# Semaphore thresholds around the last batch's softmax denominators, divided context and first output-projection banks

A Trainium2 kernel in raw Bass, reviewed for correctness before it was run.

## The reference

~~~python
import numpy as np
import jax
import jax.numpy as jnp
def _softmax(x, axis=-1):
    return jax.nn.softmax(x, axis=axis)
def _gelu(x):
    return jax.nn.gelu(x, approximate=True)
def _silu(x):
    return jax.nn.silu(x)
def _sigmoid(x):
    return jax.nn.sigmoid(x)
def _layernorm(x, axis=-1, eps=1e-05):
    m = jnp.mean(x, axis=axis, keepdims=True)
    v = jnp.var(x, axis=axis, keepdims=True)
    return (x - m) / jnp.sqrt(v + eps)
def _scatter_add(tgt, idx, src, axis=0):
    return tgt.at[idx].add(src)
def _segment_sum(src, seg, n):
    return jax.ops.segment_sum(src, seg, n)
kernel_name = 'mk_perceiver_d1_seqx_r4_888383'
def setup_inputs(seed: int=0):
    np.random.seed(seed)
    _w = jnp.asarray
    def _rec_inputs():
        import jax
        import jax.numpy as jnp
        _rk = jax.random.key(seed)
        x = -0.0003929 + 0.9999 * jax.random.normal(jax.random.fold_in(_rk, 1), (8, 64, 512), jnp.float32)
        _lenS = 64 - jax.random.randint(jax.random.fold_in(_rk, 7), (8,), 0, max(1, 64 // 4) + 1, jnp.int32)
        _lenS2 = 1601 - jax.random.randint(jax.random.fold_in(_rk, 8), (8,), 0, max(1, 1601 // 4) + 1, jnp.int32)
        _ctx_1024P = jax.random.normal(jax.random.fold_in(_rk, 11), (8, 16, 256), jnp.float32)
        _ctx_1024c = jax.random.dirichlet(jax.random.fold_in(_rk, 511), 0.3 * jnp.ones((16,), jnp.float32), (8, 1601))
        _ctx_1024t = jnp.einsum('bsk,bkd->bsd', _ctx_1024c, _ctx_1024P)
        _ctx_1024t = _ctx_1024t * jax.lax.rsqrt(jnp.mean(jnp.square(_ctx_1024t)) + 1e-12) * 0.953939
        ctx_1024 = 0.000227908 + 0.99994 * (_ctx_1024t + 0.3 * jax.random.normal(jax.random.fold_in(_rk, 611), (8, 1601, 256), jnp.float32))
        return (x, ctx_1024)
    x, ctx_1024 = _rec_inputs()
    def _L0_xattn_setup():
        import jax, jax.numpy as jnp
        import numpy as np
        EPS = 1e-05
        def rmsnorm(x, g, eps=EPS):
            var = jnp.mean(jnp.square(x), axis=-1, keepdims=True)
            return x * jax.lax.rsqrt(var + eps) * g
        key = jax.random.key(seed)
        ks = jax.random.split(key, 8)
        B, Sq, Skv = (2, 1024, 128)
        dim, cdim, H, D = (512, 256, 16, 128)
        inner = H * D
        s = lambda f: 1.0 / np.sqrt(f)
        return {'hidden_states': jax.random.normal(ks[0], (B, Sq, dim), jnp.float32), 'encoder_hidden_states': jax.random.normal(ks[1], (B, Skv, cdim), jnp.float32), 'Wq': jax.random.normal(ks[2], (dim, inner), jnp.float32) * s(dim), 'Wk': jax.random.normal(ks[3], (cdim, inner), jnp.float32) * s(cdim), 'Wv': jax.random.normal(ks[4], (cdim, inner), jnp.float32) * s(cdim), 'Wo': jax.random.normal(ks[5], (inner, dim), jnp.float32) * s(inner), 'gq': jnp.ones((D,), jnp.float32), 'gk': jnp.ones((D,), jnp.float32)}
    _L0_xattn_all = _L0_xattn_setup()
    _L0_xattn_in = {k: v for k, v in _L0_xattn_all.items() if k in ('Wq', 'Wk', 'Wv', 'Wo', 'gq', 'gk')}
    del _L0_xattn_all
    def _L0_attn_setup():
        import jax, jax.numpy as jnp
        import numpy as np
        B, T, C = (2, 512, 512)
        N_HEAD = 16
        key = jax.random.key(seed)
        k1, k2, k3 = jax.random.split(key, 3)
        scale = 1.0 / np.sqrt(C)
        return {'x': jax.random.normal(k1, (B, T, C), dtype=jnp.float32), 'w_attn': jax.random.normal(k2, (C, 3 * C), dtype=jnp.float32) * scale, 'b_attn': jnp.zeros((3 * C,), dtype=jnp.float32), 'w_proj': jax.random.normal(k3, (C, C), dtype=jnp.float32) * scale, 'b_proj': jnp.zeros((C,), dtype=jnp.float32)}
    _L0_attn_all = _L0_attn_setup()
    _L0_attn_in = {k: v for k, v in _L0_attn_all.items() if k in ('w_attn', 'b_attn', 'w_proj', 'b_proj')}
    del _L0_attn_all
    def _L0_ffn_setup():
        import jax, jax.numpy as jnp
        import numpy as np
        GROUP_SIZE = 64
        def ternary_quant(w_fp32, g=GROUP_SIZE):
            w = w_fp32.astype(jnp.bfloat16)
            w_g = w.reshape(-1, g)
            scale = jnp.clip(jnp.mean(jnp.abs(w_g), axis=-1, keepdims=True), 1e-08, None)
            q = jnp.clip(jnp.round(w_g / scale), -1, 1)
            w_hat = (q * scale).reshape(w.shape)
            return w + jax.lax.stop_gradient(w_hat - w)
        def rms_norm(x):
            eps = jnp.finfo(x.dtype).eps.astype(jnp.float32)
            xf = x.astype(jnp.float32)
            inv = jax.lax.rsqrt(jnp.mean(xf * xf, axis=-1, keepdims=True) + eps)
            return (xf * inv).astype(x.dtype)
        key = jax.random.key(seed)
        k1, k2, k3 = jax.random.split(key, 3)
        B, S, D = (2, 512, 512)
        H = 4 * D
        x = jax.random.normal(k1, (B, S, D), dtype=jnp.float32).astype(jnp.bfloat16)
        w_gate_up = jax.random.normal(k2, (2 * H, D), dtype=jnp.float32) * 0.02
        w_proj = jax.random.normal(k3, (D, H), dtype=jnp.float32) * 0.02
        return {'x': x, 'w_gate_up': w_gate_up, 'w_proj': w_proj}
    _L0_ffn_all = _L0_ffn_setup()
    _L0_ffn_in = {k: v for k, v in _L0_ffn_all.items() if k in ('w_gate_up', 'w_proj')}
    del _L0_ffn_all
    return {'x': x, 'ctx_1024': ctx_1024, 'L0_xattn_Wq': _L0_xattn_in['Wq'], 'L0_xattn_Wk': _L0_xattn_in['Wk'], 'L0_xattn_Wv': _L0_xattn_in['Wv'], 'L0_xattn_Wo': _L0_xattn_in['Wo'], 'L0_xattn_gq': _L0_xattn_in['gq'], 'L0_xattn_gk': _L0_xattn_in['gk'], 'L0_attn_w_attn': _L0_attn_in['w_attn'], 'L0_attn_b_attn': _L0_attn_in['b_attn'], 'L0_attn_w_proj': _L0_attn_in['w_proj'], 'L0_attn_b_proj': _L0_attn_in['b_proj'], 'L0_ffn_w_gate_up': _L0_ffn_in['w_gate_up'], 'L0_ffn_w_proj': _L0_ffn_in['w_proj']}
def reference(x, ctx_1024, L0_xattn_Wq, L0_xattn_Wk, L0_xattn_Wv, L0_xattn_Wo, L0_xattn_gq, L0_xattn_gk, L0_attn_w_attn, L0_attn_b_attn, L0_attn_w_proj, L0_attn_b_proj, L0_ffn_w_gate_up, L0_ffn_w_proj):
    import jax
    import jax.numpy as jnp
    def _L0_xattn_ref(hidden_states, encoder_hidden_states, Wq, Wk, Wv, Wo, gq, gk):
        import jax, jax.numpy as jnp
        import numpy as np
        EPS = 1e-05
        def rmsnorm(x, g, eps=EPS):
            var = jnp.mean(jnp.square(x), axis=-1, keepdims=True)
            return x * jax.lax.rsqrt(var + eps) * g
        B, Sq, _ = hidden_states.shape
        Skv = encoder_hidden_states.shape[1]
        D = gq.shape[0]
        H = Wq.shape[1] // D
        scale = 1.0 / np.sqrt(D)
        q = (hidden_states @ Wq).reshape(B, Sq, H, D)
        k = (encoder_hidden_states @ Wk).reshape(B, Skv, H, D)
        v = (encoder_hidden_states @ Wv).reshape(B, Skv, H, D)
        q = rmsnorm(q, gq)
        k = rmsnorm(k, gk)
        scores = jnp.einsum('bqhd,bkhd->bhqk', q, k) * scale
        attn = jax.nn.softmax(scores, axis=-1)
        out = jnp.einsum('bhqk,bkhd->bqhd', attn, v)
        out = out.reshape(B, Sq, H * D)
        return out @ Wo
    def _L0_attn_ref(x, w_attn, b_attn, w_proj, b_proj):
        import jax, jax.numpy as jnp
        import numpy as np
        B, T, C = (2, 512, 512)
        N_HEAD = 16
        Bb, Tt, Cc = x.shape
        hd = Cc // N_HEAD
        qkv = x @ w_attn + b_attn
        q, k, v = jnp.split(qkv, 3, axis=-1)
        def heads(t):
            return t.reshape(Bb, Tt, N_HEAD, hd).transpose(0, 2, 1, 3)
        q, k, v = (heads(q), heads(k), heads(v))
        att = jnp.einsum('bhqd,bhkd->bhqk', q, k) * hd ** (-0.5)
        causal = jnp.tril(jnp.ones((Tt, Tt), dtype=bool))
        att = jnp.where(causal[None, None], att, -jnp.inf)
        att = jax.nn.softmax(att, axis=-1)
        out = jnp.einsum('bhqk,bhkd->bhqd', att, v)
        out = out.transpose(0, 2, 1, 3).reshape(Bb, Tt, Cc)
        return out @ w_proj + b_proj
    def _L0_ffn_ref(x, w_gate_up, w_proj):
        import jax, jax.numpy as jnp
        import numpy as np
        GROUP_SIZE = 64
        def ternary_quant(w_fp32, g=GROUP_SIZE):
            w = w_fp32.astype(jnp.bfloat16)
            w_g = w.reshape(-1, g)
            scale = jnp.clip(jnp.mean(jnp.abs(w_g), axis=-1, keepdims=True), 1e-08, None)
            q = jnp.clip(jnp.round(w_g / scale), -1, 1)
            w_hat = (q * scale).reshape(w.shape)
            return w + jax.lax.stop_gradient(w_hat - w)
        def rms_norm(x):
            eps = jnp.finfo(x.dtype).eps.astype(jnp.float32)
            xf = x.astype(jnp.float32)
            inv = jax.lax.rsqrt(jnp.mean(xf * xf, axis=-1, keepdims=True) + eps)
            return (xf * inv).astype(x.dtype)
        wq_gu = ternary_quant(w_gate_up)
        gu = jnp.einsum('bsd,hd->bsh', x, wq_gu)
        gate, up = jnp.split(gu, 2, axis=-1)
        h = jax.nn.silu(gate) * up
        hn = rms_norm(h)
        wq_p = ternary_quant(w_proj)
        return jnp.einsum('bsh,dh->bsd', hn, wq_p)
    x = x + _L0_xattn_ref(_layernorm(x, axis=-1), ctx_1024, L0_xattn_Wq, L0_xattn_Wk, L0_xattn_Wv, L0_xattn_Wo, L0_xattn_gq, L0_xattn_gk)
    x = x + _L0_attn_ref(_layernorm(x, axis=-1), L0_attn_w_attn, L0_attn_b_attn, L0_attn_w_proj, L0_attn_b_proj)
    x = x + _L0_ffn_ref(_layernorm(x, axis=-1), L0_ffn_w_gate_up, L0_ffn_w_proj)
    return x
_drawn_inputs = setup_inputs
def setup_inputs(seed=0):
    import zlib
    import numpy as np
    out = dict(_drawn_inputs(seed))
    spreads = {'L0_xattn_gq': (1.0, 0.2),
     'L0_xattn_gk': (1.0, 0.2),
     'L0_attn_b_attn': (0.0, 0.1),
     'L0_attn_b_proj': (0.0, 0.1)}
    factors = {}
    for name, (base, spread) in spreads.items():
        noise = np.random.default_rng([zlib.crc32(name.encode()), seed]).standard_normal(out[name].shape)
        drawn = base * np.exp(spread * noise) if base else spread * noise
        out[name] = jnp.asarray(drawn.astype(out[name].dtype))
    for name, factor in factors.items():
        out[name] = (out[name] * factor).astype(out[name].dtype)
    return out
~~~

## The kernel before

This version failed with a data race:

~~~text
PsumBankConflict: PSUM bank conflict (core 0): PE WRITE(ps) and the earlier DVE READ(ps) both use PSUM bank 6, partitions 0-31, and nothing orders them: the earlier instruction is DVE instruction #1713 and engine PE is only synchronized with DVE instructions through #1712. Two engines may not access one 2048-byte PSUM bank within the same 32-partition quadrant at the same time, reads included and whether or not their bytes overlap (here partitions 0-127 on DVE and 0-127 on PE): the bank is one single-ported RAM per partition and the hardware does not arbitrate. On trn2 the NEFF runs to completion and NRT reports TRAINIUM_NC_ERROR_TYPE_PSUM_COLLISION (NRT_EXEC_COMPLETED_WITH_ERR, code 1004), a colliding read can return corrupted data and a colliding Activation or DVE write is mostly dropped; measured for every pairing of a PE write, an Activation read or write and a DVE read or write in one block, clean across quadrants and across banks. Order the two with a semaphore wait, or put them on different banks. (neuron-cc's scheduler fences such pairs, in a pass concourse does not run; Tile serializes the accesses to each PSUM bank.)
Prior Instruction I-12547 : DVE TensorTensor wait:S[sum_spread]>=8 out=[dt.float32@run_sum_101_set+256:[[1024, 128], [1, 256]]] in=[dt.float32@ps_set+3328:[[4096, 128], [1, 256]], dt.float32@recip_103_set+256:[[1024, 128], [1, 256]]] op=AluOpType.mult  update:S[sum_refined]++1
[cut]
~~~

Parts that the change does not touch are left out, as marked.

~~~python
import itertools
from contextlib import ExitStack
import concourse.bass as bass
import numpy as np
from concourse import mybir
F32 = mybir.dt.float32
F32R = mybir.dt.float32r
BF16 = mybir.dt.bfloat16
ALU = mybir.AluOpType
ACT = mybir.ActivationFunctionType
AX_X = mybir.AxisListType.X
P = 128
BANK = 512
KIB = 1024
class Region:
    def __init__(self, nc, start, end):
        self.nc, self.at, self.end = nc, start, end
    def take(self, name, shape, dt=F32):
        size = int(np.prod(shape[1:])) * mybir.dt.size(dt)
        size = -(-size // 32) * 32
        assert self.at + size <= self.end, (name, self.at, size, self.end)
        t = self.nc.alloc_sbuf_tensor_at(name, shape, dt, offset=self.at)
# ... lines 23 to 30 left out
def perceiver_block(nc, x, ctx, ctxT, wq, wk, wkT, wv, wo, gq, gk, w_attn, b_qk, b_v, w_proj, b_proj,
                    wguT, wpT, out):
    B, TQ, DM = x.shape
    TK, CD = ctx.shape[1], ctx.shape[2]
    HD = gq.shape[0]
    H = wq.shape[1] // HD
    NT = B * TQ
    MT = NT // P
    KD = DM // P
    KC = CD // P
    HQ = H * TQ
    GH = BANK // HD
    NG = H // GH
    TT = -(-TK // P)
    SH = 16
    SD = DM // SH
    FF = wpT.shape[0]
    FT = FF // P
    NJ = FF // BANK
    NQK = 2 * DM // P
    GROUP = 64
    LN_EPS = 1e-5
    FFN_EPS = float(np.finfo(np.float32).eps)
    assert HD == P and HQ == 2 * BANK and NT == BANK and DM == BANK and KC == 2 and MT == 4 and NG == 4
    with ExitStack() as whole:
        def sem(name):
            return whole.enter_context(nc.semaphore(name))
        ps = whole.enter_context(nc.psum_tensor("ps", [P, 8 * BANK], F32))
        def bank(i, n=1):
            return ps[:, i * BANK:(i + n) * BANK]
        qk_dram = nc.dram_tensor("qk_scratch", [B, P, KC * HQ], F32, kind="Internal").ap()
        pc_dram = nc.dram_tensor("pc_scratch", [B, P, KC * HQ], F32, kind="Internal").ap()
        tern_dram = nc.dram_tensor("ternary_scratch", [P, 3 * NJ, 4, BANK], BF16, kind="Internal").ap()
# ... lines 64 to 108 left out
        RING = 14
# ... lines 110 to 113 left out
        N = len(tiles)
        PART = 8
        LAST = (B - 1) * TT
# ... lines 117 to 119 left out
        FIRST_SLOT = TT + 1
        HELD = slots_done[-1]
        assert len(steps) == N and slots_done[N - PART + 3] == LAST and HELD == LAST + 4
        SUB_IN = {LAST: [LAST], LAST + 1: [LAST + 1], LAST + 2: [LAST + 2, LAST + 3, LAST + 4],
                  LAST + 3: [LAST + 5, LAST + 6]}
        EARLY_CN = {N - 10 + i: LAST + PART - 2 + i for i in range(4)}
# ... lines 126 to 217 left out
        LATE_BLOCKS = 8
# ... lines 219 to 257 left out
        NP = len(pieces)
        FQ_STEPS = (4, 7)
# ... lines 260 to 287 left out
        shifted, exped, p_hi_done, p_lo_done = sem("shifted"), sem("exped"), sem("p_hi_done"), sem("p_lo_done")
        summed, sum_spread, sum_guessed, sum_refined = (
            sem("summed"), sem("sum_spread"), sem("sum_guessed"), sem("sum_refined"))
        av_mm, evacuated, pc_stored = sem("av_mm"), sem("evacuated"), sem("pc_stored")
        sum_split, ones_done = sem("sum_split"), sem("ones_done")
        part_steps = sem("part_steps")
# ... lines 294 to 329 left out
        sum_count = max_count
        def evacuations(b, part=None):
            if part is not None:
                return KC * b + part + 1
# ... lines 334 to 358 left out
        WIDEN_EARLY = ("POOL", "ACT", "POOL", "POOL")
        WIDEN_LATE = ("DVE", "POOL", "ACT", "POOL")
# ... lines 361 to 379 left out
        GATE_BANKS, UP_BANKS = (0, 6), (1, 7)
        Q_BANKS, T_BANKS, F_BANKS = (7, 0, 1), (2, 3), (4, 5, 6)
        NQT = NG * MT
        FILL = range(1, TT + 1)
        def keys_bank(s, g):
            return (0, 1, 7, 0)[g] if s == 0 else (1, 6, 7, 0)[g] if s in FILL else 1 - g % 2
        WK_STEPS = (6, 6, 7, 7, 10, 10, 11, 11)
        S_BANK, AV_BANK, PART_AV_BANK, PART_SUM_BANK, O_BANK = 2, 4, 0, 6, 4
        WHOLE = 2
        QK_BANKS = ((0, 1, 4, 5), (4, 5, 6, 7))
        A_BANKS, OUT_BANKS = (6, 0), (1, 7)
        BY_HEADS = (1, 3)
        QK_CHUNKS = [(m0, j) for m0 in (0, 2) for j in range(NQK)]
        def value_bank(head):
            return AV_BANK if head == 0 else (head + 1) % 2
        PW = BANK // P
        HPB = SH // 4
        width = GH * TQ
        def pe_program(pe):
# ... lines 399 to 492 left out
            def denominators(v):
# ... lines 494 to 500 left out
                for half in range(2):
                    hh, dst = slice(half * BANK, (half + 1) * BANK), bank(PART_SUM_BANK + half)
                    if v == N - 1:
                        pe.matmul(dst, ones[:], run_sum_hi[:, hh], start=False, stop=False)
# ... lines 505 to 510 left out
            def weighted_context(v, c2):
# ... lines 512 to 517 left out
                if t == 0 and b > 0:
                    pe.wait_ge(evacuated, evacuations(b - 1, c2))
                if v == 0 and c2 == 0:
                    pe.wait_ge(k_squared, NG * FILL.stop)
# ... lines 522 to 526 left out
                cc = slice(c2 * P, (c2 + 1) * P)
                c_hi, c_lo = context_split(v)
                hi, lo = numerators(v)
                for half in range(2):
                    hh = slice(half * BANK, (half + 1) * BANK)
                    done = products(pe, bank(first + c2 * 2 + half), c_hi[:, cc], c_lo[:, cc], hi[:, hh], lo[:, hh], t == 0 or v == LAST + PART,
                                    t == TT - 1 or v == LAST + PART - 1)
                if c2 == 1 and v == LAST + PART:
                    done = denominators(v)
                done.then_inc(av_mm, 1)
            def last_context():
                v = N - 1
                c_hi, c_lo = context_split(v)
                hi, lo = numerators(v)
                pe.wait_ge(p_lo_done, N)
                denominators(v)
                pe.wait_ge(cn_lo_done, N)
                for half in range(2):
                    hh = slice(half * BANK, (half + 1) * BANK)
                    for c2 in range(KC):
                        cc = slice(c2 * P, (c2 + 1) * P)
                        done = products(pe, bank(PART_AV_BANK + c2 * 2 + half), c_hi[:, cc], c_lo[:, cc], hi[:, hh],
                                        lo[:, hh], False, True)
                    done.then_inc(av_mm, 1)
            BEHIND_BANK = {0: ((), (), (), ()), 2: ((), (), (0,), (1,)), 4: ((), (0,), (1, 2), (3,))}
            for s in range(N):
                context = [(u - 1, c2) for u in steps[s] if u > 0 for c2 in range(KC)]
                behind = BEHIND_BANK[len(context)] if s < N - 1 else ((0,), (1,), (), ())
                for g in range(NG):
                    if s > 0 or g > 1:
                        key_bank(s, g)
                    if s == 0 and g == 2:
                        for c in range(KC):
                            fold(NG - 1, c)
                    if s == 2 and g % 2 == 0:
                        for half in range(2):
                            scores(g // 2, half)
                    if g < 2 and s > 2:
                        scores(s - 1, g)
                    if g == 3 and s in piece_at:
                        ternary_groups(s, piece_at[s])
                    for v, c2 in [context[i] for i in behind[g]]:
                        weighted_context(v, c2)
            for half in range(2):
                scores(N - 1, half)
            for v in range(HELD - 1, N - 1):
                for c2 in range(KC):
                    weighted_context(v, c2)
            last_context()
            def value(head, b0, b1):
                i, bk = head % NH3, value_bank(head)
                pe.wait_ge(wv_lo_done, head + 1)
                pe.wait_ge(pc_lo_done, heads_low(head) - (1 if b1 < B else 0))
                if head == 0:
                    pe.wait_ge(part_steps, KC + 2)
                elif head < 3:
                    pe.wait_ge(part_steps, KC + 2 + 2 * KC * head)
                else:
                    pe.wait_ge(oT_lo_done, head - 1)
                for k in range(KC):
                    sums_hi, sums_lo = (pc[:, b0:b1].rearrange("p b q -> p (b q)") for pc in (pc_hi[i][:, k], pc_lo[:, i, k]))
                    done = products(pe, bank(bk)[:, b0 * TQ:b1 * TQ], wv_hi[:, i, k], wv_lo[:, i, k], sums_hi, sums_lo,
                                    k == 0, k == KC - 1)
                if b1 == B:
                    done.then_inc(value_mm, 1)
            def value_output(m, heads):
                cols = slice(m * P, (m + 1) * P)
                pe.wait_ge(oT_lo_done, heads[-1] + 1)
                pe.wait_ge(wo_lo_done, heads[-1] + 1)
                if heads[0] == 0 and O_BANK + m == PART_SUM_BANK + 1:
                    pe.wait_ge(sum_refined, 2 * (B - 1) + 2 * (NG - 1) + 1)
                for hd in heads:
                    done = products(pe, bank(O_BANK + m), oT_hi[:, hd % NH3, cols], oT_lo[:, hd % NH3, cols],
                                    wo_hi[:, hd % NH4], wo_lo[:, hd % NH4], hd == 0, hd == H - 1)
                if heads[-1] == H - 1:
                    done.then_inc(o_done, 1)
                elif len(heads) == 1 and m == MT - 1:
                    done.then_inc(wo_mm, 1)
            value(0, 0, B - 1)
            value(0, B - 1, B)
            value(1, 0, B)
            for head in range(H - NH3):
                for m in range(MT):
                    value_output(m, [head])
                for h in (2,) if head == 0 else (3, 4) if head == 1 else (head + 3,):
                    value(h, 0, B)
            for m in range(2):
                value_output(m, (13, 14))
                value_output(m, (15,))
            value_output(2, (13, 14, 15))
            def y_turn(m):
                pe.wait_ge(ln_norm, MT + m + 1)
                if m >= 2:
                    pe.wait_ge(ln_lo, MT + m - 1)
                for k in range(KD):
                    t = pe.transpose(bank(2 + m % 2)[:, k * P:(k + 1) * P], normed[:, m % 2, k * P:(k + 1) * P],
                                     ident[:])
                t.then_inc(ln_turned, 1)
            def qk_chunk(m0, j):
                n, jj, i = j // PW, j % PW, QK_CHUNKS.index((m0, j))
                ws, toks = slice(jj * P, (jj + 1) * P), slice(m0 * P, (m0 + 2) * P)
                if j == 0:
                    pe.wait_ge(ln_lo, MT + m0 + 2)
                    pe.wait_ge(wa_lo_done, 2 * KD)
                if i < 2:
                    pe.wait_ge(oT_lo_done, H - i)
                elif i < 4:
                    pe.wait_ge(x1_done, i - 1)
                elif m0 == 2 and j < 2:
                    pe.wait_ge(qk_biased, i - 1)
                elif m0 == 2 and j < 4:
                    pe.wait_ge(x1_done, j + 1)
                else:
                    pe.wait_ge(qk_biased, i - 3)
                for k in range(KD):
                    done = products(pe, bank(QK_BANKS[m0 // 2][j % 4])[:, 0:2 * P], wa_hi[:, n, k, ws], wa_lo[:, n, k, ws],
                                    yT_hi[:, k, toks], yT_lo[:, k, toks], k == 0, k == KD - 1)
                done.then_inc(qk_mm, 1)
            def values(m, parts):
                bk = 6 + m % 2
                cols = slice(m * P, (m + 1) * P)
                if parts[0] == 0:
                    if m == 0:
                        pe.wait_ge(wa_lo_done, 3 * KD)
                    if m < 2:
                        pe.wait_ge(qk_biased, 2 * NQK - 1 + m)
                    else:
                        pe.wait_ge(v_biased, m - 1)
                for k in parts:
                    done = products(pe, bank(bk), yT_hi[:, k, cols], yT_lo[:, k, cols], wa2_hi[:, k], wa2_lo[:, k],
                                    k == 0, k == KD - 1)
                if parts[-1] == KD - 1:
                    done.then_inc(v_mm, 1)
            def causal_scores(m):
                pe.wait_ge(qk_biased, NQK if m < 2 else 2 * NQK)
                if m == 0:
                    pe.wait_ge(ln_lo, MT + MT)
                else:
                    pe.wait_ge(causal_scaled, 4 * m)
                for j in range(HPB):
# ... lines 667 to 842 left out
        def dve_program(dve):
# ... lines 844 to 1049 left out
            def sum_refine(b):
                dve.wait_ge(sum_guessed, 2 * (b + 1))
                dve.wait_ge(pc_stored, 16 * b)
                dve.tensor_tensor(pc_out[:, 0], col_sum[:], recip[:], ALU.mult).then_inc(sum_refined, 1)
                dve.wait_ge(sum_refined, 2 * b + 1)
                dve.scalar_tensor_tensor(out=recip[:], in0=pc_out[:, 0], scalar=2.0, in1=recip[:],
                                         op0=ALU.subtract, op1=ALU.mult, reverse0=True).then_inc(sum_refined, 1)
                dve.wait_ge(sum_refined, 2 * b + 2)
            def last_refine(g):
                first, half = 2 * (B - 1) + 2 * g, g // 2
                cols, in_half = slice(g * width, (g + 1) * width), slice(g % 2 * width, (g % 2 + 1) * width)
                dve.wait_ge(sum_guessed, 2 * (B - 1) + 2 * half + 2)
                dve.wait_ge(sum_spread, B + half)
                dve.tensor_tensor(run_sum[:, cols], bank(PART_SUM_BANK + half)[:, in_half], recip[:, cols],
                                  ALU.mult).then_inc(sum_refined, 1)
                dve.wait_ge(sum_refined, first + 1)
                dve.scalar_tensor_tensor(out=recip[:, cols], in0=run_sum[:, cols], scalar=2.0, in1=recip[:, cols],
                                         op0=ALU.subtract, op1=ALU.mult, reverse0=True).then_inc(sum_refined, 1)
                dve.wait_ge(sum_refined, first + 2)
            def evacuate(b):
                for c2 in range(KC):
                    dve.wait_ge(av_mm, KC * b * TT + KC * (TT - 1) + c2 + 1)
                    dve.tensor_tensor(pc_out[:, c2], bank(AV_BANK + 2 * c2, 2), recip[:], ALU.mult).then_inc(evacuated, 1)
            def last_heads(g):
                cols = slice(g * width, (g + 1) * width)
# ... lines 1075 to 1081 left out
            def divide_parts(g):
                cols, dst = last_heads(g)
                dve.wait_ge(part_steps, KC + 2 + KC * (g + 1))
                dve.tensor_tensor(dst, dst, recip[:, cols].unsqueeze(1).broadcast_to([P, KC, width]),
                                  ALU.mult).then_inc(evacuated, 1)
            def ternary_scale(i):
                dve.wait_ge(w_groups, i + 1)
# ... lines 1089 to 1258 left out
            def add_value_output(m):
                dve.wait_ge(o_done, m + 1)
                dve.tensor_tensor(resid[:, m, :], resid[:, m, :], bank(O_BANK + m), ALU.add).then_inc(x1_done, 1)
            def y_stats(m):
                stats(m, (x1_done, m + 1), 1)
# ... lines 1264 to 1404 left out
        def act_program(act):
# ... lines 1406 to 1551 left out
            def sum_hi():
                act.wait_ge(sum_split, 1)
                act.wait_ge(sum_refined, 2 * (B - 1))
                act.wait_ge(evacuated, evacuations(B - 2))
                act.copy(run_sum_hi[:], run_sum[:]).then_inc(sum_split, 1)
            def sum_log(b):
                act.wait_ge(sum_spread, b + 1)
                if b > 0:
                    act.wait_ge(evacuated, evacuations(b - 1))
                act.activation(recip[:], col_sum[:], ACT.Ln).then_inc(sum_guessed, 1)
            def sum_guess(b):
                act.wait_ge(sum_guessed, 2 * b + 1)
                act.activation(recip[:], recip[:], ACT.Exp, scale=-1.0).then_inc(sum_guessed, 1)
            def last_guess(half):
                first, hh = 2 * (B - 1) + 2 * half, slice(half * BANK, (half + 1) * BANK)
                act.wait_ge(sum_spread, B + half)
                act.activation(recip[:, hh], bank(PART_SUM_BANK + half), ACT.Ln).then_inc(sum_guessed, 1)
                act.wait_ge(sum_guessed, first + 1)
                act.activation(recip[:, hh], recip[:, hh], ACT.Exp, scale=-1.0).then_inc(sum_guessed, 1)
# ... lines 1571 to 1606 left out
                    elif tiles[u][1] > 0:
                        for v in SUB_IN.get(u, [u]):
                            exponential(v)
                key_square(s, 1)
                if s == N - 1:
                    numerator_hi(HELD)
                    exponential(HELD + 2)
                if s + 2 < N:
                    high_cT(s + 2)
                for u in slots[:1]:
                    if tiles[u][1] == 0:
                        exponential(u)
                if two:
                    exponential(slots[1])
                if s in piece_at:
                    ternary_abs(piece_at[s])
                for u in slots:
                    if u > 0 and tiles[u - 1][1] == TT - 1:
                        sum_log(tiles[u - 1][0])
                        sum_guess(tiles[u - 1][0])
                if tiles[s][0] + 1 < B and tiles[s][1] in FQ_STEPS:
                    high_fq(tiles[s][0] + 1, FQ_STEPS.index(tiles[s][1]))
                key_square(s, 2)
                if s < N - 1:
                    for u in slots[-1:]:
                        numerator_hi(u)
                else:
                    high_cn(HELD)
                    high_cn(HELD + 1)
                if s == 0:
                    for c in range(KC):
                        fold_copies(NG - 1, c, NQT + 2 + c)
                key_square(s, 3)
                if s < N - 1:
                    for u in slots[-1:] if s < N - 2 else (HELD - 2, HELD - 1):
                        high_cn(u)
                    if s in EARLY_CN:
                        high_cn(EARLY_CN[s])
                if s >= FILL.stop:
                    key_guess(s)
            second = LAST + PART
            numerator_hi(second - 3)
            numerator_hi(second - 2)
            exponential(second - 1)
            numerator_hi(second - 1)
            exponential(second)
            numerator_hi(second)
            exponential(second + 1)
            part_factor()
            numerator_hi(second + 1)
            exponential(second + 2)
            high_cn(second + 2)
            numerator_hi(second + 2)
            exponential(second + 3)
            high_cn(second + 3)
            numerator_hi(second + 3)
            high_cn(second + 4)
            exponential(second + 4)
            sum_hi()
            numerator_hi(second + 4)
            for head in range(NH3):
                high_head_weights(head)
            def high_pc(head):
                g, h, i = head // GH, head % GH, head % NH3
                qs = slice(h * TQ, (h + 1) * TQ)
                if h == 0:
                    for c2 in range(KC):
                        act.wait_ge(pc_in[2 * (g % 2) + c2], 16 * (g // 2 + 1))
                if head == GH:
                    act.wait_ge(evacuated, evacuations(B - 1))
                if head >= NH3:
                    act.wait_ge(value_mm, head - NH3 + 1)
                for k in range(KC):
                    act.copy(pc_hi[i][:, k], pc_raw[g % 2][:, :, k, qs]).then_inc(pc_hi_done, 1)
            def high_pc_early(head):
                qs = slice(head * TQ, (head + 1) * TQ)
                for k in range(KC):
                    if head == 0:
                        act.wait_ge(pc_in[k], 16)
                    else:
                        act.wait_ge(av_mm, KC * (N - 1))
                    act.copy(pc_hi[head][:, k, 0:B - 1], pc_raw[0][:, 0:B - 1, k, qs]).then_inc(pc_hi_done, 1)
            def high_pc_last(head):
                qs = slice(head * TQ, (head + 1) * TQ)
                act.wait_ge(evacuated, KC * (B - 1) + 1)
                act.copy(pc_hi[head][:, :, B - 1], pc_raw[0][:, B - 1, :, qs]).then_inc(pc_hi_done, 1)
            def high_wa(n, k):
                if k == 0:
                    act.wait_ge(wa_in[n], 16)
                    if n == 2:
                        act.wait_ge(pc_lo_done, heads_low(H - 1))
                    if n == 3:
                        act.wait_ge(qk_mm, 2 * NQK - NQK // 2)
                act.copy(wa_split[n][0][:, k], wa_raw[n][:, k]).then_inc(wa_hi_done, 1)
            high_pc_early(0)
            high_pc_early(1)
            last_guess(0)
            last_guess(1)
            high_pc_last(0)
            high_pc_last(1)
            for head in range(H):
                act.wait_ge(value_mm, head + 1)
                if head >= NH3:
                    act.wait_ge(wo_mm, head - NH3 + 1)
                act.copy(oT_hi[:, head % NH3], bank(value_bank(head))).then_inc(oT_hi_done, 1)
                if head + 2 < H:
                    if head + 2 >= NH3:
                        high_head_weights(head + 2)
                    high_pc(head + 2)
                if head >= 3 * GH:
                    for n in range(2):
                        high_wa(n, head - 3 * GH)
            def causal_exp(m):
                act.wait_ge(causal_shift, m + 1)
                act.activation(sc[:, m % 2], sc[:, m % 2], ACT.Exp).then_inc(causal_exped, 1)
            def causal_exp_heads(m, heads):
                act.wait_ge(causal_shift, m + 1)
                for h in heads:
                    row = sc[:, m % 2, h]
                    done = act.activation(row, row, ACT.Exp, bias=row_max[:, m % 2, h:h + 1],
                                          accum_out=row_scale[:, m % 2, h:h + 1])
                if heads[-1] == SH - 1:
                    done.then_inc(causal_exped, 1)
            def qk_bias(m0, j):
                act.wait_ge(qk_mm, QK_CHUNKS.index((m0, j)) + 1)
                if (m0, j) == (0, 0):
                    act.wait_ge(bias_in[0], 16)
                act.activation(qkT[:, j, m0 * P:(m0 + 2) * P], bank(QK_BANKS[m0 // 2][j % 4])[:, 0:2 * P],
                               ACT.Identity, bias=bias_qk[:, j:j + 1]).then_inc(qk_biased, 1)
            def widen(blk, k):
                if blk == 0:
                    act.wait_ge(w_bf_in, 16)
                elif blk == LATE_BLOCKS:
                    act.wait_ge(w_bf_in, 2 * 16)
                act.copy(wt[:, blk, k], w_bf[:, blk, k]).then_inc(wide_act, 1)
            for k in range(KD):
                high_wa(2, k)
            for m in range(2):
                high_turned(m, 2 + m % 2, yT_hi, 1)
# ... lines 1746 to 1822 left out
        def pool_program(pool):
# ... lines 1824 to 1864 left out
            for s in range(N):
# ... lines 1866 to 1872 left out
                for u in steps[s]:
                    if u < LAST and tiles[u][1] == TT - 1:
                        b = tiles[u][0]
                        pool.wait_ge(summed, (TT - 1) * (b + 1))
                        if b > 0:
                            pool.wait_ge(sum_refined, 2 * b)
                        pool.partition_all_reduce(col_sum[:], run_sum[:], P,
                                                  bass.bass_isa.ReduceOp.add).then_inc(sum_spread, 1)
# ... lines 1881 to 1883 left out
            NEG = -1.0e30
            pool.wait_ge(av_mm, KC * N)
            pool.wait_ge(evacuated, evacuations(B - 1))
            pool.memset(mask[:], 0.0).then_inc(consts, 1)
            pool.memset(mask_b[:], 0.0).then_inc(consts, 1)
# ... lines 1889 to 1948 left out
        def sp_program(sp):
            def load_wq(g):
                if g >= 2:
                    sp.wait_ge(wq_lo_done, KD * (g - 1))
                if g == 0:
                    for k in range(KD):
                        sp.dma_start(wq_raw[:, 0, k], wq_v[:, k, 0:BANK]).then_inc(
                            wq0_in[k] if k < KD - 1 else wq_in[0], 16)
                    return
                sp.dma_start(wq_raw[:, g % 2], wq_v[:, :, g * BANK:(g + 1) * BANK]).then_inc(wq_in[g % 2], 16)
            def load_wkT(g):
                if g >= 2:
                    sp.wait_ge(wkT_lo_done, KC * (g - 1))
                sp.dma_start(wkT_raw[:, g % 2], wkT_v[:, g * GH:(g + 1) * GH, :]).then_inc(wkT_in[g % 2], 16)
            def load_wk(i):
                if i >= 2:
                    sp.wait_ge(wk_lo_done, i - 1)
                sp.dma_start(wk_raw[:, i % 2], wk_v[:, i // NG, i % NG * BANK:(i % NG + 1) * BANK]).then_inc(
                    wk_in[i % 2], 16)
            for m in range(MT):
                sp.dma_start(resid[:, m, :], x_rows[m * P:(m + 1) * P, :]).then_inc(x_in[m], 16)
                if m == 1:
                    load_wq(0)
            load_wkT(0)
            load_wq(1)
            sp.dma_start(gain[:], gq.rearrange("(d a) -> d a", a=1)).then_inc(gain_in, 16)
            load_wkT(1)
            load_wq(2)
            sp.wait_ge(gain_in, 16)
            sp.dma_start(gk_col[:], gk.rearrange("(d a) -> d a", a=1)).then_inc(gain_in, 16)
            load_wkT(2)
            load_wk(0)
            load_wk(1)
            load_wq(3)
            for i in range(2, 6):
                load_wk(i)
            load_wkT(3)
            load_wk(6)
            load_wk(7)
            def load_cT(s):
                b, t, n = tiles[s]
                if s >= 3:
                    sp.wait_ge(cT_lo_done, s - 2)
                n = min(P, TK - first_row[t])
                sp.dma_start(cT_raw[:, s % 3, :, 0:n], cT_v[b, :, :, first_row[t]:first_row[t] + n]).then_inc(
                    cT_in[s % 3], 16)
            def load_cn(i):
                b, t, n = tiles[cn_seq[i]]
                if i >= 3:
                    sp.wait_ge(cn_lo_done, i - 2)
                sp.dma_start(cn_raw[0:n, i % 3, :], ctx[b, first_row[t]:first_row[t] + n, :]).then_inc(cn_in[i % 3], 16)
            def load_fq(b, k):
                sp.wait_ge(fq_lo_done, KC * b + k)
                sp.dma_start(fq_raw[:], qk_dram[b][:, k * HQ:(k + 1) * HQ]).then_inc(fq_in, 16)
            def load_piece(i):
                if i > 0:
                    sp.wait_ge(w_abs_sgn, 2 * i)
                sp.dma_start(w_raw[:], pieces[i][0]).then_inc(w_in, 16)
            def load_v_weights(g):
                if g >= 2:
                    sp.wait_ge(wv_lo_done, GH * (g - 1))
                    sp.wait_ge(wo_lo_done, GH * (g - 1))
                sp.dma_start(wv_raw[:, g % 2], wv_v[:, :, g * BANK:(g + 1) * BANK]).then_inc(wv_in[g % 2], 16)
                sp.dma_start(wo_raw[:, g % 2], wo_v[:, g * GH:(g + 1) * GH, :]).then_inc(wo_in[g % 2], 16)
            def load_pc(g, b0, b1):
                for c2 in range(KC):
                    first = c2 * HQ + g * width
                    sp.dma_start(pc_raw[g % 2][:, b0:b1, c2, :],
                                 pc_dram[b0:b1, :, first:first + width].rearrange("b p n -> p b n")).then_inc(
                                     pc_in[2 * (g % 2) + c2], 16)
            def store_context(b):
                sp.wait_ge(evacuated, evacuations(b) if b < B - 1 else KC * b + 3)
                dst = pc_dram[b].rearrange("p (k n) -> p k n", k=KC)
                if b < B - 1:
                    sp.dma_start(dst, pc_out[:]).then_inc(pc_stored, 16)
                else:
                    sp.dma_start(dst[:, :, 2 * width:], pc_out[:, :, 2 * width:]).then_inc(pc_stored, 16)
            load_cT(0)
            load_cT(1)
            load_cT(2)
            for s in range(N):
                if s + 3 < N:
                    load_cT(s + 3)
                if s == FIRST_SLOT - 1:
                    sp.wait_ge(fold_mm, GH * KC * NG)
                    load_cn(0)
                    load_cn(1)
                for u in steps[s] + ([EARLY_CN[s]] if s in EARLY_CN else []):
                    load_cn(cn_at[u] + 2)
                    if 1 < u < HELD and tiles[u - 1][1] == 0:
                        store_context(tiles[u - 1][0] - 1)
                if s == 1:
                    sp.wait_ge(fold_out[0], 16 * NG)
                    sp.wait_ge(fold_out[1], 16 * NG)
                    sp.wait_ge(fold_kept, KC * NG)
                    load_fq(1, 0)
                    load_piece(0)
                if tiles[s][1] == FQ_STEPS[0] and tiles[s][0] + 1 < B:
                    load_fq(tiles[s][0] + 1, 1)
                if tiles[s][1] == FQ_STEPS[1] and tiles[s][0] + 2 < B:
                    load_fq(tiles[s][0] + 2, 0)
                if s in piece_at:
                    i = piece_at[s]
                    if i + 1 < NP:
                        load_piece(i + 1)
                    sp.wait_ge(w_out_done, i + 1)
                    sp.dma_start(pieces[i][1], w_out[:]).then_inc(w_stored, 16)
            for i in range(cn_at[HELD - 1] + 3, N):
                load_cn(i)
            sp.wait_ge(scores_mm, N)
            sp.wait_ge(w_stored, 16 * NP)
            load_v_weights(0)
            sp.wait_ge(scaled, N)
            sp.wait_ge(pc_stored, 16 * (B - 1))
            load_pc(0, 0, B - 1)
            load_v_weights(1)
            sp.wait_ge(shifted, N)
            load_pc(1, 0, B - 1)
            sp.wait_ge(evacuated, KC * (B - 1) + 3)
            sp.dma_start(bias_qk[:], b_qk).then_inc(bias_in[0], 16)
            sp.dma_start(bias_v[:], b_v.partition_broadcast(P)).then_inc(bias_in[1], 16)
            sp.dma_start(bias_o[:], b_proj.partition_broadcast(P)).then_inc(bias_in[2], 16)
            store_context(B - 1)
            for head in range(H):
                if head in (1, GH + 1):
                    g = head // GH
                    load_v_weights(g + 2)
                    sp.wait_ge(pc_lo_done, heads_low(GH * (g + 1) - 1))
                    sp.wait_ge(pc_stored, 16 * B)
                    load_pc(g + 2, 0, B)
                if head == 3 * GH - 2:
                    sp.wait_ge(pc_lo_done, heads_low(3 * GH - 1))
                    sp.dma_start(wa_raw[0], wa_src[0]).then_inc(wa_in[0], 16)
                    sp.dma_start(wa_raw[1], wa_src[1]).then_inc(wa_in[1], 16)
            sp.wait_ge(pc_lo_done, heads_low(H - 1))
            sp.dma_start(wa_raw[2], wa_src[2]).then_inc(wa_in[2], 16)
            sp.wait_ge(wa_lo_done, 2 * KD)
            sp.wait_ge(o_done, MT)
            sp.dma_start(wa_raw[3], wa_src[3]).then_inc(wa_in[3], 16)
            sp.dma_start(w_bf[:, 0:LATE_BLOCKS], tern_dram[:, 0:LATE_BLOCKS]).then_inc(w_bf_in, 16)
            sp.wait_ge(v_mm, MT)
            sp.wait_ge(w_bf_in, 16)
            sp.dma_start(w_bf[:, LATE_BLOCKS:], tern_dram[:, LATE_BLOCKS:]).then_inc(w_bf_in, 16)
            for m in range(MT):
                sp.wait_ge(y_done, m + 1)
                sp.dma_start(out_rows[m * P:(m + 1) * P, :], y_out[:, m]).then_inc(out_stored, 16)
            sp.wait_ge(out_stored, 16 * MT)
        with nc.Block() as block:
            block.tensor(pe_program)
            block.vector(dve_program)
            block.scalar(act_program)
            block.gpsimd(pool_program)
            block.sync(sp_program)
def kernel(**inputs):
    import concourse.bacc as bacc
    from concourse.bass_utils import run_bass_kernel_spmd
    arr = {k: np.asarray(v) for k, v in inputs.items()}
    laid_out = {
        "x": arr["x"],
        "ctx": arr["ctx_1024"],
        "ctxT": arr["ctx_1024"].transpose(0, 2, 1),
        "wq": arr["L0_xattn_Wq"],
        "wk": arr["L0_xattn_Wk"],
        "wkT": arr["L0_xattn_Wk"].T,
        "wv": arr["L0_xattn_Wv"],
        "wo": arr["L0_xattn_Wo"],
        "gq": arr["L0_xattn_gq"],
        "gk": arr["L0_xattn_gk"],
        "w_attn": arr["L0_attn_w_attn"],
        "b_qk": arr["L0_attn_b_attn"][:1024].reshape(8, 128).T,
        "b_v": arr["L0_attn_b_attn"][1024:],
        "w_proj": arr["L0_attn_w_proj"],
        "b_proj": arr["L0_attn_b_proj"],
        "wguT": arr["L0_ffn_w_gate_up"].T,
        "wpT": arr["L0_ffn_w_proj"].T,
    }
    nc = bacc.Bacc("TRN2", target_bir_lowering=False, num_devices=1)
    arrays, args = {}, {}
    for name, a in laid_out.items():
        a = np.ascontiguousarray(a)
        arrays[f"in_{name}"] = a
        args[name] = nc.dram_tensor(f"in_{name}", a.shape, mybir.dt.from_np(a.dtype), kind="ExternalInput").ap()
    out = nc.dram_tensor("out", arr["x"].shape, F32, kind="ExternalOutput").ap()
    perceiver_block(nc, out=out, **args)
    r = run_bass_kernel_spmd(nc, [arrays], core_ids=[0])
    return r.results[0]["out"]
~~~

## The change

The last batch's reciprocal denominators are refined one head group at a time from PSUM banks 6 and 7, and the context is divided by them group by group. The change makes the first output-projection matmul into each of those banks wait until the vector engine has finished its last read of that bank. It also sets the `evacuated` thresholds by group. The scalar engine starts group 1 once two groups are divided, and the DMA queue stores groups 2 and 3, and loads the biases, once all groups are divided.

~~~diff
--- before.py
+++ after.py
@@ -592,10 +592,10 @@
             def value_output(m, heads):
                 cols = slice(m * P, (m + 1) * P)
                 pe.wait_ge(oT_lo_done, heads[-1] + 1)
                 pe.wait_ge(wo_lo_done, heads[-1] + 1)
-                if heads[0] == 0 and O_BANK + m == PART_SUM_BANK + 1:
-                    pe.wait_ge(sum_refined, 2 * (B - 1) + 2 * (NG - 1) + 1)
+                if heads[0] == 0 and O_BANK + m >= PART_SUM_BANK:
+                    pe.wait_ge(sum_refined, 2 * (B - 1) + 4 * (O_BANK + m - PART_SUM_BANK) + 3)
                 for hd in heads:
                     done = products(pe, bank(O_BANK + m), oT_hi[:, hd % NH3, cols], oT_lo[:, hd % NH3, cols],
                                     wo_hi[:, hd % NH4], wo_lo[:, hd % NH4], hd == 0, hd == H - 1)
                 if heads[-1] == H - 1:
@@ -1672,9 +1672,9 @@
                 if h == 0:
                     for c2 in range(KC):
                         act.wait_ge(pc_in[2 * (g % 2) + c2], 16 * (g // 2 + 1))
                 if head == GH:
-                    act.wait_ge(evacuated, evacuations(B - 1))
+                    act.wait_ge(evacuated, KC * (B - 1) + 2)
                 if head >= NH3:
                     act.wait_ge(value_mm, head - NH3 + 1)
                 for k in range(KC):
                     act.copy(pc_hi[i][:, k], pc_raw[g % 2][:, :, k, qs]).then_inc(pc_hi_done, 1)
@@ -2016,9 +2016,9 @@
                     sp.dma_start(pc_raw[g % 2][:, b0:b1, c2, :],
                                  pc_dram[b0:b1, :, first:first + width].rearrange("b p n -> p b n")).then_inc(
                                      pc_in[2 * (g % 2) + c2], 16)
             def store_context(b):
-                sp.wait_ge(evacuated, evacuations(b) if b < B - 1 else KC * b + 3)
+                sp.wait_ge(evacuated, evacuations(b))
                 dst = pc_dram[b].rearrange("p (k n) -> p k n", k=KC)
                 if b < B - 1:
                     sp.dma_start(dst, pc_out[:]).then_inc(pc_stored, 16)
                 else:
@@ -2063,9 +2063,9 @@
             load_pc(0, 0, B - 1)
             load_v_weights(1)
             sp.wait_ge(shifted, N)
             load_pc(1, 0, B - 1)
-            sp.wait_ge(evacuated, KC * (B - 1) + 3)
+            sp.wait_ge(evacuated, evacuations(B - 1))
             sp.dma_start(bias_qk[:], b_qk).then_inc(bias_in[0], 16)
             sp.dma_start(bias_v[:], b_v.partition_broadcast(P)).then_inc(bias_in[1], 16)
             sp.dma_start(bias_o[:], b_proj.partition_broadcast(P)).then_inc(bias_in[2], 16)
             store_context(B - 1)
~~~

## The check

The check is the build for the chip, then a run in the instruction-level simulator with its race detector on. The run must end, and the outputs must be finite and agree with the reference within bounds. The ways it can end:

A. it passes
B. a data race: two accesses to the same memory (SBUF, PSUM or DRAM) that nothing orders, a PSUM bank conflict among them
C. a semaphore race: a wait that different increments can meet, or an increment or clear that is not ordered with a wait and can change what the wait sees
D. deadlock or hang: instructions wait on each other for ever, whether the build finds the cycle, the simulator stops, or the run times out
E. NaN or inf turns up in an output or on the way
F. wrong values: finite, but they differ from the reference by more than the check allows
G. a read of memory that was never written or still holds another tile's data, or an access out of bounds
H. the build refuses the kernel: no space, an operand or instruction that the hardware rules do not allow, or a check of the builder such as low-precision accumulation
I. the chip stops the program with an error

## The review, before the run

**PSUM banks 6 and 7, the reported conflict.** `last_refine(g)` reads `bank(PART_SUM_BANK + half)` with `half = g // 2`, so groups 0 and 1 read bank 6 and groups 2 and 3 read bank 7. With B = 8, the earlier batches leave `sum_refined` at 14. Each `last_refine` adds two, the first from the instruction that reads PSUM. Those reads complete at 15, 17, 19 and 21.

`value_output` writes bank `O_BANK + m`, so m = 2 is bank 6 and m = 3 is bank 7. The new threshold `2 * (B - 1) + 4 * (O_BANK + m - PART_SUM_BANK) + 3` gives 17 and 21, the last read of each bank. The old code had no wait at m = 2. The reported instruction, reading `ps_set+3328` (bank 6, column 256), is group 1's read, which 17 covers. The Trainium skill's PSUM page asks for ordering by bank and quadrant, and this wait gives it.

**The scalar engine's reads of the same banks.** `last_guess(half)` reads the bank before its two `sum_guessed` increments. `last_refine` waits for `2 * (B - 1) + 2 * half + 2`, so 17 and 21 cover these reads transitively. Later heads accumulate on the same engine, and the wait at `heads[0] == 0` is enough.

**Deadlock from the new PE wait.** m = 3 already waited for 21 and follows m = 2 directly. `wo_mm` is incremented only at `m == MT - 1`, so nothing can depend on m = 2 alone. Waiting for 17 one step earlier adds no cycle.

**Semaphore uniqueness.** The visible increments of `sum_refined` and `evacuated` are all on the vector engine, in program order. `last_refine` waits on its own absolute counts, which forces groups 0, 1, 2, 3; any other order would stall.

**`evacuated`, the place that deserves the least trust.** Seven `evacuate(b)` calls give 14, and one increment per `divide_parts(g)` brings the total to 18. The return value of `evacuations(B - 1)` and the order of the divide calls are not shown.
- A value of 16 would make the `high_pc` edit pointless, and 17 would make the old special case in `store_context` redundant. 18 fits every use.
- With divides in order 0, 1, 2, 3, `KC * (B - 1) + 2` = 16 means group 1 is divided. That is what `high_pc(GH)` reads in `pc_raw[1]`.
- The store of `pc_out[:, :, 2 * width:]` needs groups 2 and 3, hence 18. The old 17 would have let the DMA read group 3 during its divide.
- If the divides ran 0, 2, 3, 1, the old numbers would be right, and 16 would let `high_pc(GH)` race with `divide_parts(1)`. The refine order and the deliberate rewrite argue against this.

**Weaker synchronisation on the scalar engine.** It now passes head 4 knowing only two divides. Up to head 12 it writes ring slots of `pc_hi`, `oT_hi` and head weights already in use. The later `high_wa` follows `wa_in`, whose DMA is issued after SP waited for all divides. No lost ordering is visible.

**SP waiting for 18.** Both weight groups for heads 0–7 and both early context groups are loaded before this wait. The divides need `part_steps` and `sum_refined`, neither of which depends on later SP work. There is no visible cycle.

**Buffer reuse.** `load_pc(2, 0, B)` waits for `heads_low(3)` and `16 * B` stores, so `pc_raw[0]` is free and DRAM holds groups 2 and 3. Bias loads and the pool's mask memsets come after every divide has read `recip`.

**PSUM banks 0 to 5.** `value(1)` writes bank 0 after `part_steps` 8 and `value(2)` writes bank 1 after 12, matching the part reads. `value_output(0, [0])` overwrites bank 4 after `oT_lo_done` 1.

**Shapes, dtypes, numerics.** These are untouched; only semaphore waits and their thresholds change. The remaining doubt is hidden code that runs after the old stopping point.

A 0.68, B 0.20, C 0.02, D 0.04, E 0.01, F 0.02, G 0.02, H 0.005, I 0.005

Forecast: A.

## The result

The version passed the check. It also gave the right result on a Trainium2 chip.

## Why

**PSUM bank 6.** The failed run pins this place down. It names the read of `ps_set+3328` with `wait:S[sum_spread]>=8`. Column 3328 is 6 × 512 + 256, and 8 is `B + half` with `half` 0, so the instruction is the multiply of `last_refine(1)`.

The report says that PE knew DVE only up to one instruction earlier. After the denominators are made, the first visible PE write into bank 6 is `value_output(2, [0])`. The old condition `O_BANK + m == PART_SUM_BANK + 1` held for m = 3 alone, so m = 2 had no wait on `sum_refined`. That it is this write is inferred, because the report is cut.

The new line is `pe.wait_ge(sum_refined, 2 * (B - 1) + 4 * (O_BANK + m - PART_SUM_BANK) + 3)`. Batches 0 to 6 leave the count at 14, and each `last_refine(g)` adds two. The four reads end at 15, 17, 19 and 21. Bank 6 is read by groups 0 and 1, bank 7 by groups 2 and 3, so the last reads are at 17 and 21. Those are the two values of the formula.

A `+ 1` in place of `+ 3` would give 15 at bank 6. That covers only group 0's read and leaves open the very read that was reported (not run).

**ScalarE reads of the same banks.** `last_guess(half)` reads the bank before it raises `sum_guessed`. The refine waits for 16 and 18 on that semaphore, so 17 and 21 on `sum_refined` also stand behind the `Ln` read.

**No new cycle.** In PE code `value_output(2, [0])` comes just before `value_output(3, [0])`, which already waited for 21. On DVE the refine's own waits on absolute counts put group 1 before group 3. A PE that could reach 21 can reach 17.

**`evacuated`.** Seven batches give 14, and each `divide_parts(g)` adds one. `high_pc_last` waits for 15 to read group 0, so group 0 is divided first.

`high_pc(GH)` now waits for `KC * (B - 1) + 2`, which is 16. By its own count that is enough only if group 1 is the second to be divided. The copy also stands behind `value_mm` 3, and PE issues `value(2, 0, B)` after its wait for 21 on `sum_refined`, so the clean run under the race detector supports that order without proving it. One less, 15, would leave the divide of group 1 to that longer chain, which covers it if the divide stands before the multiply of `last_refine(3)` on DVE (not run).

**The store of groups 2 and 3.** `store_context` now waits for `evacuations(B - 1)`, taken as 18, all four divides. With groups 0 and 1 first, the old 17 meant that one of the two stored groups might still be in its divide. The old version stopped at the PSUM conflict, so no run shows what the old 17 would have done.

**Progress of the DMA queue.** SP issues `load_pc(1, 0, B - 1)` and the first two weight groups before it waits for all divides. ScalarE therefore has its group 1 input for the earlier batches without that wait, and the run ended.

**Not settled.** The edits came in together, so the pass does not show which were needed apart from the bank 6 wait. The value of `evacuations(B - 1)` and the calls that order the divides are in lines left out; 18 and the order are inferred from the waits and the pass.

## On a chip

By itself the simulator pass need not settle whether the hardware's approximate `Ln` and `Exp`, which seed the reciprocal in `last_guess`, stay accurate enough after one refinement step. This rests on the Trainium skill's page "ScalarE: Activation LUTs", which says the table results are not fp32-exact. The chip run reported here gave the right result.

## The review in hindsight

The forecast was right. The step that decided it was the count "Those reads complete at 15, 17, 19 and 21", set against thresholds 17 and 21 and tied to the reported address `ps_set+3328`. That closed the one fault that a run had shown.

One step was weak. Against the divide order 0, 2, 3, 1 the review wrote "The refine order and the deliberate rewrite argue against this." That an edit looks deliberate is no evidence, and the refine order alone does not fix the order of later divides. A visible line bears on it more directly, though it does not prove it: the `part_steps` threshold of `divide_parts` rises with `g`. That `high_pc_last` needs group 0 at 15 does not help, since 0, 2, 3, 1 also begins with group 0.

"Matching the part reads" also went further than the visible code, since those reads are in lines left out. The 0.20 kept for a data race was a fair price for the unseen order.

## What to carry to other kernels

When a PSUM bank gets a new writer, list every earlier read or write of that bank by another engine, number the semaphore value each one leaves, and check, bank by bank, that the writer's waits stand behind every one of them, directly or through another engine. A guard whose condition picks one bank out of a pair needs a check of the other bank. A threshold that counts some but not all of the groups names a particular group only under certain orders, so read the order together with the number.
